# A change to a kernel

A Trainium2 kernel in raw Bass. Each change is traced through the code before it is run; then its result is given, and at the end why.

## The inputs

From the reference program:

~~~python
kernel_name = 'mk_metaformer_d2_conv_nchw256_r4_5c0ffc'
~~~

The reference program's inputs, by name, type and shape:

~~~text
x: float32 [4, 64, 56, 56]
L0_conv_conv1_w: float32 [16, 64]
L0_conv_bn_gamma: float32 [16]
L0_conv_bn_beta: float32 [16]
L0_conv_bn_mean: float32 [16]
L0_conv_bn_var: float32 [16]
L0_conv_conv2_w: float32 [196, 16]
L0_conv_conv2_b: float32 [196]
L0_ffn_gate_w: float32 [64, 16]
L0_ffn_gate_b: float32 [16]
L0_ffn_w1: float32 [16, 64, 128]
L0_ffn_w2: float32 [16, 64, 128]
L0_ffn_w3: float32 [16, 128, 64]
L1_conv_S1s: float32 [48, 64, 3, 3]
L1_conv_S2s: float32 [6, 72, 64]
L1_conv_U1s: float32 [6, 8, 64]
L1_conv_U2s: float32 [432, 64, 3, 3]
L1_conv_bias: float32 [64]
L1_ffn_U_i: float32 [64, 64]
L1_ffn_V_i: float32 [64, 64]
L1_ffn_b_i: float32 [64]
L1_ffn_U_f: float32 [64, 64]
L1_ffn_V_f: float32 [64, 64]
L1_ffn_b_f: float32 [64]
L1_ffn_U_c: float32 [64, 64]
L1_ffn_V_c: float32 [64, 64]
L1_ffn_b_c: float32 [64]
L1_ffn_U_o: float32 [64, 64]
L1_ffn_V_o: float32 [64, 64]
L1_ffn_b_o: float32 [64]
~~~

## The kernel

This version passes the check below. Parts that the changes do not touch are left out, as marked.

~~~python
import concourse.bass as bass
from concourse import mybir
from contextlib import ExitStack
F32 = mybir.dt.float32
F16 = mybir.dt.float16
I32 = mybir.dt.int32
U32 = mybir.dt.uint32
ACT = mybir.ActivationFunctionType
ALU = mybir.AluOpType
AX = mybir.AxisListType
B, C, H, W = 4, 64, 56, 56
Q = B // 2
TOK = Q * W
K7, PAD7 = 7, 3
G, GC, CR = 4, 16, 16
E, HID = 16, 128
TERMS, RANK = 6, 8
LR = TERMS * RANK
LK = 108
NK = TERMS * RANK * 9 // LK
HALF = W // 2
LN_C_EPS, LN_T_EPS, BN_EPS = 1e-6, 1e-5, 1e-5
RSQRT_MAGIC = 1597463007
NEWTON = 3
GSCALE, WSCALE = 1024.0, 64.0
O_MIN = 2.0 ** -24 - 1.0
GRID = 1.5 * 2.0 ** 13
CMHALF, C15, CONE, CZERO, CHALF = range(5)
LEAD = 4
LAG = 5
XN_ROWS = PAD7 + H + LEAD
N3_TOP = 4
N3_ROWS = N3_TOP + H + 3
X_ROWS = H + LAG
TAPS = [(i, j0, n) for i in range(K7) for j0, n in ((0, 4), (4, 3))]
NT = len(TAPS)
EG = 2
NG = E // EG
MEAN_AT = (0, 1)
CONV1_AT = 0
VAR_AT = (3, 4)
RSB_AT = (8, 9)
TAP_AT = [2, 5, 6, 7, 10, 14] + list(range(15, 23))
LEAD_TAP_AT = list(range(2, 2 + NT))
LOGIT_AT, DUP_AT = 11, 12
GATE_AT = ("12b", "13a", "14a", "14a", "15b", "16b", "17b", "18b", "19b")
DT_AT = 20
EX0, EXP = 23, 3
LEAD_DT_AT = EX0 + 2
CONV_AT = [EX0 + 1 + EXP * k for k in range(9)]
OUT3_AT, RES3_AT, OUT2_AT = 49, 50, 51
PRODUCTS = 3 + 2 * 3
SLOT = (1, 0, 2)
PRE1_AT = {6: (0,), 7: (1,), 13: (2,), 14: (3,), 15: (4,), 16: (5,), 17: (6,), 18: (7,), 19: (8,)}
PRE0_AT = {50: (0, 1), 51: (2, 3), 52: (4, 5), 53: (6, 7), 54: (8,)}
def build_program(nc, x, conv1_w, bn_gamma, bn_beta, bn_mean, bn_var, conv2_w, conv2_b, gate_w, gate_b,
                  w1, w2, w3, S1s, S2s, U1s, U2s, conv_bias, U_i, V_i, b_i, U_c, V_c, b_c, U_o, V_o, b_o, out):
    with ExitStack() as ctx:
        def sb(name, shape, dt=F32):
            return ctx.enter_context(nc.sbuf_tensor(name, shape, dt))
        def pb(name):
            return ctx.enter_context(nc.psum_tensor(name, [128, 512], F32))
        def sem(name):
            return ctx.enter_context(nc.semaphore(name))
        X = sb("X", [128, X_ROWS, Q, W])
        XN = sb("XN", [128, XN_ROWS, Q, W + 2 * PAD7])
        N3 = sb("N3", [128, N3_ROWS, Q, W + 2])
        SL = sb("SL", [128, 4, Q, W])
        XC = sb("XC", [128, 4, Q, W])
        SQ = sb("SQ", [128, 4, Q, W])
        VE = sb("VE", [TOK, 4, 2])
        RS_Y = sb("RS_Y", [TOK, 4, 2])
        RS_T = sb("RS_T", [TOK, 4, 2])
        RS_V = sb("RS_V", [TOK, 4, 2])
        RSE = sb("RSE", [TOK, 4, 2, C])
        RSB = sb("RSB", [128, 4, Q, W])
        CST = sb("CST", [128, 5])
        XN2 = sb("XN2", [128, TOK])
        XN4 = sb("XN4", [128, Q, W])
        RES3 = sb("RES3", [128, Q, W])
        RES4_NEXT = sb("RES4_NEXT", [128, Q, W])
        RES4 = sb("RES4", [128, Q, W])
        W1C = sb("W1C", [128, 3, 2, CR])
        REP = sb("REP", [33, 128])
        W2T = sb("W2T", [33, G * K7 * K7])
        BNV = sb("BNV", [CR, 4])
        BNT = sb("BNT", [CR, 4])
        BNS = sb("BNS", [CR, 2])
        BN = sb("BN", [96, 2])
        PM3 = sb("PM3", [96, 3, 2])
        PM = sb("PM", [128, 2])
        MHI = sb("MHI", [128, 1])
        MLO = sb("MLO", [128, 1])
        W2HI = sb("W2HI", [128, G * K7 * K7], F16)
        W2LO = sb("W2LO", [128, G * K7 * K7], F16)
        W2A = sb("W2A", [128, G * K7 * K7], F16)
        W2M = sb("W2M", [128, 2, G, K7 * K7], F16)
        WT = sb("WT", [128, K7 * K7, 2, G, GC], F16)
        RED = sb("RED", [128, TOK], F16)
        REDF = sb("REDF", [128, TOK])
        PROD = sb("PROD", [128, NT, 4 * TOK])
        WM = sb("WM", [128, 2, 2, E, HID], F16)
        W3 = sb("W3", [128, E, C])
        GW = sb("GW", [128, 2, E])
        GB = sb("GB", [1, 2, E])
        SEL = sb("SEL", [64, 2, E, HID], F16)
        DP = sb("DP", [64, TOK], F16)
        DH = sb("DH", [2 * E, TOK], F16)
        XS = sb("XS", [128, 2 * TOK], F16)
        XH = sb("XH", [128, 2 * TOK], F16)
        LG = sb("LG", [TOK, 2, E])
        MX = sb("MX", [TOK, 2, 8])
        NMX = sb("NMX", [TOK, 2])
        IX = sb("IX", [TOK, 2, 8], U32)
        IXF = sb("IXF", [TOK, 2, 8])
        EX = sb("EX", [TOK, 2, E])
        DM = sb("DM", [TOK, 2, 2, E])
        D1 = sb("D1", [TOK, 2, E])
        DS = sb("DS", [TOK, 2])
        DR = sb("DR", [TOK, 2])
        DD = sb("DD", [TOK, 2, E])
        IOTI = sb("IOTI", [TOK, E], I32)
        IOT = sb("IOT", [TOK, E])
        TH = sb("TH", [128, EG * 2 * TOK])
        UU = sb("UU", [128, EG * 2 * TOK])
        VV = sb("VV", [128, EG * 2 * TOK])
        HD = sb("HD", [128, EG, 2, TOK])
        S1 = sb("S1", [LR, C, 9])
        U1 = sb("U1", [LR, C])
        U2 = sb("U2", [LK, NK, C, 9])
        S2 = sb("S2", [LK, NK, C])
        WC = sb("WC", [128, 9, 128])
        CB = sb("CB", [128, 1])
        UW = sb("UW", [128, 2, 3, 2, C])
        VF = sb("VF", [128, 3, C])
        VH = sb("VH", [128, 3, C], F16)
        VW = sb("VW", [128, 3, 2, C], F16)
        VN = sb("VN", [128, 3, 2, C], F16)
        BW = sb("BW", [1, 3, 2, C])
        ONE = sb("ONE", [1, 2 * TOK])
        HIST = sb("HIST", [128, W, B])
        G4 = sb("G4", [128, B, 4])
        O5 = sb("O5", [128, 2, B, 5])
        HR5 = sb("HR5", [128, B, 5], F16)
        HL5 = sb("HL5", [128, B, 5], F16)
        OUT = sb("OUT", [128, Q, W])
        ID = sb("ID", [128, 128])
        IDUP = sb("IDUP", [128, 2, 128])
        MEAN = sb("MEAN", [128, 128])
        MEAN2 = sb("MEAN2", [128, 2])
        GATES = [pb(f"GATES{k}") for k in range(2)]
        CT = pb("CT")
        TAPB = pb("TAPB")
        H1B = pb("H1B")
        H2B = pb("H2B")
        DB = pb("DB")
        YB = pb("YB")
        ADD4 = CT[:, 0:16].rearrange("z (b k) -> z b k", k=4)
        CELL = CT[:, 16:32].rearrange("z (b k) -> z b k", k=4)
        TC5 = CT[:, 32:52].rearrange("z (b k) -> z b k", k=5)
        gates = [g[:, 0:HALF * B * 3].rearrange("z (t b k) -> z t b k", b=B, k=3) for g in GATES]
        def sems(names):
            return [sem(n) for n in names.split()]
        (ld_x, ld_rest, ld_w, ld_inv, ld_exp, set_pool, set_dve, set_pe, setup_step, mean_set, rep_set,
         wm_hi, wm_lo, lead_mean, lead_xc, lead_sq, lead_var, lead_ve, lead_rs, lead_rsb, lead_rsc, lead_xn) = sems(
            "ld_x ld_rest ld_w ld_inv ld_exp set_pool set_dve set_pe setup_step mean_set rep_set wm_hi wm_lo "
            "lead_mean lead_xc lead_sq lead_var lead_ve lead_rs lead_rsb lead_rsc lead_xn")
        (mean_done, xc_done, sq_done, var_done, ve_done, rs_step, rsb_done, rsc_done, xn_done, xn4_done) = norm_sems = sems(
            "mean_done xc_done sq_done var_done ve_done rs_step rsb_done rsc_done xn_done xn4_done")
        (conv1_done, relu_done, redlo_done, tap_done, prod_done, acc_step) = inv_sems = sems(
            "conv1_done relu_done redlo_done tap_done prod_done acc_step")
        (dup_done, logit_done, xhi_done, xslo_done, gat_step, ngmax_done, exp_done, dT_done, dp_step,
         h1_done, h2_done, tanh_done, u_done, v_done, db_done, hd_done, w3_done) = expert_sems = sems(
            "dup_done logit_done xhi_done xslo_done gat_step ngmax_done exp_done dT_done dp_step h1_done h2_done "
            "tanh_done u_done v_done db_done hd_done w3_done")
        (conv_done, slot3_done, res3_done, slot2_done, slot1_done, res4_done, res4n_done) = row_sems = sems(
            "conv_done slot3_done res3_done slot2_done slot1_done res4_done res4n_done")
        (pre0_done, pre1_done, gates_done, gact_done, o1_done, rec_done, hc_done, cell_done, tc_done, hr_done,
         h_done, hl_done, ocopy_done, oadd_done, ostored) = lstm_sems = sems(
            "pre0_done pre1_done gates_done gact_done o1_done rec_done hc_done cell_done tc_done hr_done h_done "
            "hl_done ocopy_done oadd_done ostored")
        N_X = 2 * Q
        ctx.enter_context(nc.allow_non_contiguous_dma(reason="small weights, transposed once"))
        block = ctx.enter_context(nc.Block())
        x_dram = x.rearrange("(q p) c h w -> p c q h w", p=2)
        out_v = out.rearrange("(q p) c h w -> p c h q w", p=2)
        def col(v):
            return v.rearrange("(a b) -> a b", b=1)
        def row(v):
            return v.rearrange("(a b) -> a b", a=1)
        def columns_twice(a):
            return a.unsqueeze(1).broadcast_to([a.shape[0], 2, a.shape[1]])
        halves = [slice(64 * p, 64 * p + 64) for p in range(2)]
        staged = [PROD[:, 5 * k:5 * k + 5, :].rearrange("z a b -> z (a b)")[:, 0:E * HID].rearrange("z (e n) -> z e n", e=E)
                  for k in range(2)]
        FIRST = LAG + 1
        def x_loads(a, b):
            return [(X[64 * p:64 * p + 64, a:b, q, :], x_dram[p, :, q, a:b, :]) for p in range(2) for q in range(Q)]
# ... lines 199 to 206 left out
        for p, h in enumerate(halves):
            w_loads += [(GW[h, p, :], gate_w), (GB[:, p, :], row(gate_b)), (CB[h, :], col(conv_bias))]
            w_loads += [(UW[h, p, k, :, :], columns_twice(u)) for k, u in enumerate((U_c, U_i, U_o))]
            w_loads += [(VF[h, k, :], v) for k, v in enumerate((V_c, V_i, V_o))]
        w_loads += [(BW[:, k, :, :], columns_twice(row(v))) for k, v in enumerate((b_c, b_i, b_o))]
        counted = norm_sems + inv_sems + expert_sems + row_sems + lstm_sems
        first_pass = (h1_done, h2_done, db_done, tanh_done, u_done, v_done, hd_done, w3_done)
        @block.sync
        def _(sp):
            for c in counted:
                sp.sem_inc(c, 16 if c is ostored else 1 + NG if c in first_pass else 1)
            sp.wait_ge(set_pool, 5)
            for dst, src in inv_loads:
                sp.dma_start(dst, src).then_inc(ld_inv, 16)
            for dst, src in exp_loads:
                sp.dma_start(dst, src).then_inc(ld_exp, 16)
            for dst, src in w_loads:
                sp.dma_start(dst, src).then_inc(ld_w, 16)
            for dst, src in x_loads(FIRST, H):
                sp.dma_start(dst, src).then_inc(ld_rest, 16)
            with sp.Fori(0, H) as r:
                sp.wait_ge(oadd_done, 1 + 2 * r + 2)
                for p in range(2):
                    sp.dma_start(out_v[p, :, r, :, :], OUT[64 * p:64 * p + 64, :, :]).then_inc(ostored, 16)
            sp.wait_ge(ostored, 16 + 32 * H)
        def tap_at(lstm):
            return TAP_AT if lstm else LEAD_TAP_AT
        def dt_at(lstm):
            return DT_AT if lstm else LEAD_DT_AT
        def tap_bank(g, lstm):
            return TAPB if lstm or g % 2 == 0 else GATES[1]
        def h1_bank(k, lstm):
            return H1B if lstm or k % 2 == 0 else CT
        def const(k, like):
            shape = list(like.shape)
            c = CST[0:shape[0], k:k + 1]
            for _ in range(len(shape) - 2):
                c = c.unsqueeze(1)
            return c.broadcast_to(shape)
        def keep(pool, dst, src):
            return pool.tensor_tensor(dst, src, const(CONE, src), ALU.mult)
        def rsqrt(pool, y, t, nv, v, done, base):
            pool.tensor_tensor(nv, v, const(CMHALF, v), ALU.mult).then_inc(done, 1)
            pool.tensor_scalar(y.bitcast(I32), v.bitcast(I32), -0.5, float(RSQRT_MAGIC), ALU.mult, ALU.add).then_inc(done, 1)
            n = 2
            for _ in range(NEWTON):
                pool.wait_ge(done, base + n)
                pool.tensor_tensor(t, y, y, ALU.mult).then_inc(done, 1)
                pool.wait_ge(done, base + n + 1)
                pool.tensor_tensor(t, t, nv, ALU.mult).then_inc(done, 1)
                pool.wait_ge(done, base + n + 2)
                pool.tensor_tensor(t, t, const(C15, t), ALU.add).then_inc(done, 1)
                pool.wait_ge(done, base + n + 3)
                pool.tensor_tensor(y, y, t, ALU.mult).then_inc(done, 1)
                n += 4
            pool.wait_ge(done, base + n)
            for k in range(2):
                pool.tensor_tensor(RSE[:, 2 * k:2 * k + 2], y[:, 2 * k:2 * k + 2].unsqueeze(3).broadcast_to([TOK, 2, 2, C]),
                                   const(CONE, RSE[:, 2 * k:2 * k + 2]), ALU.mult).then_inc(done, 1)
        RSN = 4 + 4 * NEWTON
        ACC = NT + 2
        def next_inputs(pool, j, lstm):
            pool.wait_ge(pre0_done, 1 + j)
            if lstm:
                pool.wait_ge(pre1_done, 1 + j - LAG + 1)
            pool.tensor_tensor(XN4[:, :, :], XC[:, 3], RSB[:, 3], ALU.mult).then_inc(xn4_done, 1)
        def out_half(pool, j, half, before):
            r = j - LAG
            ws = slice(half * HALF, (half + 1) * HALF)
            pool.wait_ge(h_done, 1 + r * W + (half + 1) * HALF)
            pool.wait_ge(ostored, 16 + 32 * r)
            for p in range(2):
                pool.wait_ge(*(before if p == 0 else (ocopy_done, 1 + 4 * r + 2 * half + 1)))
                h = HIST[64 * p:64 * p + 64, ws, :].rearrange("z w (q p) -> z p q w", p=2)[:, p]
                pool.tensor_tensor(OUT[64 * p:64 * p + 64, :, ws], h,
                                   CST[64 * p:64 * p + 64, CHALF:CHALF + 1].unsqueeze(1).broadcast_to([64, Q, HALF]),
                                   ALU.mult).then_inc(ocopy_done, 1)
            pool.wait_ge(ocopy_done, 1 + 4 * r + 2 * half + 2)
            pool.tensor_tensor(OUT[:, :, ws], OUT[:, :, ws], RES4[:, :, ws], ALU.add).then_inc(oadd_done, 1)
        def pool_row(pool, j, involution, lstm):
            if lstm:
                pool.wait_ge(res4n_done, 1 + j)
                pool.wait_ge(oadd_done, 1 + 2 * (j - LAG))
                keep(pool, RES4[:, :, :], RES4_NEXT[:, :, :]).then_inc(res4_done, 1)
            pool.wait_ge(ve_done, 1 + 2 * j + 2)
# ... lines 292 to 304 left out
            if involution:
                a = ACC * j
                for g, (_, _, n) in enumerate(TAPS):
                    if g:
                        pool.wait_ge(prod_done, 1 + NT * j + g + 1)
                        pool.wait_ge(acc_step, 1 + a + g - 1)
                        pool.tensor_tensor(PROD[:, 0, 0:n * TOK], PROD[:, 0, 0:n * TOK], PROD[:, g, 0:n * TOK],
                                           ALU.add).then_inc(acc_step, 1)
                    if g == NT // 2:
                        next_inputs(pool, j, lstm)
                pool.wait_ge(acc_step, 1 + a + NT - 1)
                pool.tensor_tensor(PROD[:, 0, 0:2 * TOK], PROD[:, 0, 0:2 * TOK], PROD[:, 0, 2 * TOK:4 * TOK],
                                   ALU.add).then_inc(acc_step, 1)
                pool.wait_ge(acc_step, 1 + a + NT)
                pool.tensor_tensor(PROD[:, 0, 0:TOK], PROD[:, 0, 0:TOK], PROD[:, 0, TOK:2 * TOK],
                                   ALU.add).then_inc(acc_step, 1)
                pool.wait_ge(acc_step, 1 + a + NT + 1)
                pool.tensor_tensor(PROD[:, 0, 0:TOK], PROD[:, 0, 0:TOK],
                                   X[:, j, :, :].rearrange("z q w -> z (q w)"), ALU.add).then_inc(acc_step, 1)
            if lstm:
                out_half(pool, j, 0, (acc_step, 1 + ACC * j + NT + 2) if involution else (xn4_done, 1 + j + 1))
# ... lines 326 to 336 left out
        def _(pool):
            pool.memset(W1C[:, :, :, :], 0.0).then_inc(set_pool, 1)
            pool.memset(W2T[:, :], 0.0).then_inc(set_pool, 1)
            pool.memset(GW[:, :, :], 0.0).then_inc(set_pool, 1)
            for k, v in ((CMHALF, -0.5), (C15, 1.5), (CONE, 1.0), (CZERO, 0.0), (CHALF, 0.5)):
                last = pool.memset(CST[:, k:k + 1], v)
            last.then_inc(set_pool, 1)
            pool.memset(UW[:, :, :, :, :], 0.0).then_inc(set_pool, 1)
            pool.memset(ID[:, :], 0.0).then_inc(set_pool, 1)
            pool.wait_ge(set_pool, 6)
            pool.affine_select(out=ID[:, :], in_=ID[:, :], compare_op=ALU.not_equal, fill=1.0, base=0,
                               pattern=[[-1, 128]], channel_multiplier=1).then_inc(set_pool, 1)
            pool.memset(PM3[:, :, :], 1.0).then_inc(set_pool, 1)
            pool.wait_ge(set_pool, 8)
            pool.affine_select(out=PM3[:, :, :], in_=PM3[:, :, :], compare_op=ALU.is_ge, fill=0.0, base=0,
                               pattern=[[-32, 3], [-CR, 2]], channel_multiplier=1).then_inc(set_pool, 1)
            pool.wait_ge(set_pool, 9)
            pool.affine_select(out=PM3[:, :, :], in_=PM3[:, :, :], compare_op=ALU.is_ge, fill=0.0, base=CR - 1,
                               pattern=[[32, 3], [CR, 2]], channel_multiplier=-1).then_inc(set_pool, 1)
            pool.iota(IOTI[:, :], pattern=[[1, E]], base=0, channel_multiplier=0).then_inc(set_pool, 1)
            pool.memset(SL[:, :, :, :], 0.0).then_inc(set_pool, 1)
            pool.memset(X[:, H:X_ROWS], 0.0).then_inc(set_pool, 1)
            pool.wait_ge(ld_x, 16 * N_X)
            pool.wait_ge(set_pool, 13)
            pool.tensor_copy(SL[:, 0], X[:, LEAD, :, :]).then_inc(lead_xn, 1)
            pool.wait_ge(ld_inv, 16 * len(inv_loads))
            pool.tensor_scalar(BNT[:, 0:1], BNV[:, 3:4], BN_EPS, None, ALU.add).then_inc(set_pool, 1)
            pool.memset(BNT[:, 1:2], -0.5).then_inc(set_pool, 1)
            pool.wait_ge(set_pool, 15)
            pool.tensor_tensor(BNT[:, 2:3], BNT[:, 0:1], BNT[:, 1:2], ALU.pow).then_inc(set_pool, 1)
            pool.wait_ge(lead_ve, 1)
            rsqrt(pool, RS_Y[:, :, :], RS_T[:, :, :], RS_V[:, :, :], VE[:, :, :], lead_rs, 0)
            pool.memset(N3[:, :, :, :], 0.0).then_inc(set_pool, 1)
            pool.wait_ge(lead_rsc, 2)
            pool.wait_ge(set_dve, 1)
            for i in range(LEAD):
                pool.tensor_tensor(XN[:, i + PAD7, :, PAD7:PAD7 + W], XC[:, i], RSB[:, i], ALU.mult).then_inc(lead_xn, 1)
            with pool.Fori(0, 1) as j:
                pool_row(pool, j, True, False)
            pool.wait_ge(ld_rest, 16 * N_X)
            with pool.Fori(1, LAG) as j:
                pool_row(pool, j, True, False)
            with pool.Fori(LAG, H) as j:
                pool_row(pool, j, True, True)
            with pool.Fori(H, H + LAG) as j:
                pool_row(pool, j, False, True)
        def act_fill(act, j, t, involution, lstm, experts):
            if t == MEAN_AT[1] + 1:
                act.wait_ge(xc_done, 1 + j + 1)
                act.activation(SQ[:, :, :, :], XC[:, :, :, :], ACT.Square).then_inc(sq_done, 1)
            if t == VAR_AT[1]:
                act.wait_ge(var_done, 1 + j + 1)
                act.wait_ge(rs_step, 1 + RSN * j)
                vb = H2B[0:TOK, 0:8].rearrange("z (s p) -> z s p", s=4)
                for k, eps in ((0, LN_C_EPS), (1, LN_T_EPS)):
                    act.activation(VE[:, k:4:2], vb[:, k:4:2], ACT.Copy, bias=eps).then_inc(ve_done, 1)
            for k in range(2):
                if t == RSB_AT[k]:
                    act.wait_ge(rsb_done, 1 + 2 * j + k + 1)
                    if k == 0:
                        act.wait_ge(xn4_done, 1 + j)
                    act.activation(RSB[:, 2 * k:2 * k + 2].rearrange("z s q w -> z (s q w)"),
                                   (H2B, YB)[k][:, 0:2 * TOK], ACT.Copy).then_inc(rsc_done, 1)
            if t == CONV1_AT and involution:
                act.wait_ge(conv1_done, 1 + j + 1)
                act.wait_ge(redlo_done, 1 + j)
                act.wait_ge(tap_done, 1 + NT * j)
                for dst, a in ((RED, 0), (REDF, 64)):
                    act.activation(dst[a:96, :], TAPB[a:96, 0:TOK], ACT.Relu, scale=BN[a:96, 0:1], bias=BN[a:96, 1:2])\
                        .then_inc(relu_done, 1)
            if t == DUP_AT + 1:
                act.wait_ge(dup_done, 1 + j + 1)
                act.activation(XS[0:64, :], H1B[0:64, 0:2 * TOK], ACT.Copy).then_inc(xhi_done, 1)
                act.activation(XH[64:128, :], H1B[64:128, 0:2 * TOK], ACT.Copy).then_inc(xhi_done, 1)
            if t == LOGIT_AT + 3:
                act.wait_ge(ngmax_done, 1 + j + 1)
                for p in range(2):
                    act.activation(EX[:, p, :], LG[:, p, :], ACT.Exp, bias=NMX[:, p:p + 1]).then_inc(exp_done, 1)
            if t == dt_at(lstm):
                act.wait_ge(dT_done, 1 + j + 1)
                act.wait_ge(db_done, 1 + NG * j)
                for dst in (DP, DH):
                    act.activation(dst[0:2 * E, :], DB[0:2 * E, 0:TOK], ACT.Copy).then_inc(dp_step, 1)
            k, r = divmod(t - EX0, EXP)
            if r == 0 and 0 <= k < NG and experts:
                act.wait_ge(h1_done, 1 + NG * j + k + 1)
                if not lstm:
                    act.wait_ge(u_done, 1 + NG * j + k)
                act.activation(TH[:, :], h1_bank(k, lstm)[:, 0:EG * 2 * TOK], ACT.Tanh, scale=0.5 / WSCALE)\
                    .then_inc(tanh_done, 1)
        def act_row(act, j, involution, lstm, experts=True):
            for t in range(W):
                if lstm:
                    n = (j - LAG) * W + t
                    c, w = divmod(t, HALF)
                    act.wait_ge(gates_done, 1 + n + 1)
                    act.activation(G4[:, :, 1:4], gates[c][:, w, :, :], ACT.Tanh, scale=1 / GSCALE).then_inc(gact_done, 1)
                    act.wait_ge(cell_done, 1 + n + 1)
                    act.activation(TC5[:, :, 0:4:3], CELL[:, :, 2:3].broadcast_to([128, B, 2]), ACT.Tanh, scale=0.5)\
                        .then_inc(tc_done, 1)
                act_fill(act, j, t, involution, lstm, experts)
        @block.scalar
        def _(act):
            for dst, src in x_loads(0, FIRST):
                act.dma_start(dst, src).then_inc(ld_x, 16)
            act.wait_ge(lead_xc, 1)
            act.activation(SQ[:, :, :, :], XC[:, :, :, :], ACT.Square).then_inc(lead_sq, 1)
            act.wait_ge(lead_var, 1)
            act.activation(VE[:, :, :], H2B[0:TOK, 0:8].rearrange("z (s p) -> z s p", s=4), ACT.Copy, bias=LN_C_EPS)\
                .then_inc(lead_ve, 1)
            act.wait_ge(lead_rsb, 1)
            for k in range(2):
                act.activation(RSB[:, 2 * k:2 * k + 2].rearrange("z s q w -> z (s q w)"), (H2B, YB)[k][:, 0:2 * TOK],
                               ACT.Copy).then_inc(lead_rsc, 1)
            act.wait_ge(ld_exp, 16 * len(exp_loads))
            for k in range(2):
                act.activation(WM[:, k, 0], staged[k], ACT.Copy, scale=WSCALE).then_inc(wm_hi, 1)
            act.wait_ge(set_dve, 3)
            with act.Fori(0, 1) as j:
                act_row(act, j, True, False, experts=False)
            with act.Fori(1, LAG) as j:
                act_row(act, j, True, False)
            with act.Fori(LAG, H) as j:
                act_row(act, j, True, True)
            with act.Fori(H, H + LAG) as j:
                act_row(act, j, False, True)
        def window(row_j, i, j0, n):
            a = XN[:, row_j + i, :, j0:j0 + W]
            return bass.AP(a.tensor, a.offset, [a.ap[0], [1, n], a.ap[1], a.ap[2]])
        GAT = len(GATE_AT)
        def gating(dve, j, k):
# ... lines 468 to 471 left out
            if k == 0:
                dve.wait_ge(logit_done, 1 + j + 1)
                dve.tensor_copy(LG[:, :, :], logits)
                for p in range(2):
                    last = dve.max(MX[:, p, :], logits[:, p, :])
            elif k == 1:
                dve.tensor_scalar(NMX[:, :], MX[:, :, 0], -1.0, None, ALU.mult).then_inc(ngmax_done, 1)
                for p in range(2):
                    last = dve.max_index(IX[:, p, :], MX[:, p, :], LG[:, p, :])
            elif k == 2:
                last = dve.tensor_copy(IXF[:, :, :], IX[:, :, :])
            elif k == 3:
                last = dve.tensor_tensor(DM[:, :, :, :], IOT[:, :].unsqueeze(1).unsqueeze(1).broadcast_to(pair),
                                         IXF[:, :, 0:2].rearrange("z p m -> z m p").unsqueeze(3).broadcast_to(pair),
                                         ALU.is_equal)
            elif k == 4:
                dve.wait_ge(exp_done, 1 + 2 * j + 2)
                last = dve.tensor_tensor(DM[:, :, :, :], DM[:, :, :, :], EX[:, :, :].unsqueeze(1).broadcast_to(pair),
                                         ALU.mult)
            elif k == 5:
                last = dve.tensor_tensor(D1[:, :, :], DM[:, 0], DM[:, 1], ALU.add)
            elif k == 6:
                last = dve.tensor_reduce(DS[:, :], D1[:, :, :], AX.X, ALU.add)
            elif k == 7:
                last = dve.reciprocal(DR[:, :], DS[:, :])
# ... lines 497 to 500 left out
        def digits_rest(dve, j):
            dve.wait_ge(xhi_done, 1 + 2 * j + 2)
            dve.tensor_tensor(XS[64:128, :], H1B[64:128, 0:2 * TOK], XH[64:128, :], ALU.subtract).then_inc(xslo_done, 1)
        def dve_fill_a(dve, j, t, involution, lstm, experts):
            if t == MEAN_AT[1] + 1:
# ... lines 506 to 525 left out
            if r == 2 and 0 <= k < NG:
                dve.wait_ge(tanh_done, 1 + NG * j + k + 1)
                dve.wait_ge(v_done, 1 + NG * j + k)
                dve.scalar_tensor_tensor(out=UU[:, :], in0=TH[:, :], scalar=1.0, in1=h1_bank(k, lstm)[:, 0:EG * 2 * TOK],
                                         op0=ALU.add, op1=ALU.mult).then_inc(u_done, 1)
            if r == 0 and 0 <= k - 1 < NG:
                dve.wait_ge(h2_done, 1 + NG * j + k)
# ... lines 533 to 541 left out
        def dve_fill_b(dve, j, t, involution, lstm):
            if t == CONV1_AT + 1 and involution:
                dve.wait_ge(relu_done, 1 + 2 * j + 2)
                dve.tensor_tensor(RED[64:96, :], REDF[64:96, :], RED[64:96, :], ALU.subtract).then_inc(redlo_done, 1)
            for k in range(GAT):
                if GATE_AT[k] == f"{t}b":
                    gating(dve, j, k)
            if t == dt_at(lstm) + 1:
                dve.wait_ge(dp_step, 1 + 3 * j + 2)
                dve.tensor_tensor(DP[32:64, :], DB[0:32, 0:TOK], DH[:, :], ALU.subtract).then_inc(dp_step, 1)
        def dve_end(dve, j, t, experts):
            if t == OUT3_AT:
                dve.wait_ge(conv_done, 1 + j + 1)
                dve.wait_ge(res4n_done, 1 + j + 1)
                dve.scalar_tensor_tensor(out=SL[:, 3], in0=TAPB[:, 0:TOK].rearrange("z (q w) -> z q w", q=Q),
                                         scalar=CB[:, 0:1], in1=RES3[:, :, :], op0=ALU.add, op1=ALU.add)\
                    .then_inc(slot3_done, 1)
            if t == RES3_AT:
                dve.wait_ge(slot3_done, 1 + j + 1)
                dve.tensor_copy(RES3[:, :, :], SL[:, 2]).then_inc(res3_done, 1)
            if t == OUT2_AT:
                dve.wait_ge(w3_done, 1 + NG * (j + 1))
                dve.wait_ge(res3_done, 1 + j + 1)
                if experts:
                    dve.tensor_tensor(SL[:, 2], SL[:, 1], YB[:, 0:TOK].rearrange("z (q w) -> z q w", q=Q), ALU.add)\
                        .then_inc(slot2_done, 1)
                else:
                    dve.tensor_copy(SL[:, 2], SL[:, 1]).then_inc(slot2_done, 1)
        def dve_row(dve, j, involution, lstm, experts=True):
            for t in range(W):
                n = (j - LAG) * W + t if lstm else None
                dve_fill_a(dve, j, t, involution, lstm, experts)
                if lstm:
                    dve.wait_ge(gact_done, 1 + n + 1)
                    dve.wait_ge(hc_done, 1 + n)
                    dve.tensor_tensor_scan(CELL.rearrange("z b k -> z (b k)"), G4[:, :, :].rearrange("z b k -> z (b k)"),
                                           ADD4.rearrange("z b k -> z (b k)"), 0.0, op0=ALU.mult, op1=ALU.add)\
                        .then_inc(cell_done, 1)
                    dve.tensor_scalar(O5[:, :, :, 1:5:3],
                                      G4[:, :, 3:4].unsqueeze(1).broadcast_to([128, 2, B, 2]),
                                      O_MIN, 1.0, ALU.max, ALU.add).then_inc(o1_done, 1)
                    dve.wait_ge(o1_done, 1 + n + 1)
                    dve.reciprocal(O5[:, 1, :, 3], O5[:, 1, :, 1]).then_inc(rec_done, 1)
                dve_fill_b(dve, j, t, involution, lstm)
                dve_end(dve, j, t, experts)
                if lstm:
                    dve.wait_ge(tc_done, 1 + n + 1)
                    tc5 = TC5.rearrange("z b k -> z (b k)")
                    dve.tensor_tensor_scan(HR5[:, :, :].rearrange("z b k -> z (b k)"), O5[:, 0].rearrange("z b k -> z (b k)"),
                                           tc5, 0.0, op0=ALU.mult, op1=ALU.add).then_inc(hr_done, 1)
                    dve.wait_ge(rec_done, 1 + n + 1)
                    dve.tensor_tensor_scan(HL5[:, :, :].rearrange("z b k -> z (b k)"), O5[:, 1].rearrange("z b k -> z (b k)"),
                                           tc5, 0.0, op0=ALU.mult, op1=ALU.add).then_inc(hl_done, 1)
                    dve.tensor_tensor(HIST[:, t, :], O5[:, 1, :, 1], TC5[:, :, 0], ALU.mult).then_inc(h_done, 1)
                    dve.wait_ge(h_done, 1 + n + 1)
                    dve.scalar_tensor_tensor(out=ADD4[:, :, 2], in0=HIST[:, t, :], scalar=0.5, in1=CELL[:, :, 2],
                                             op0=ALU.mult, op1=ALU.mult).then_inc(hc_done, 1)
                    if t == EX0:
                        dve.wait_ge(ocopy_done, 1 + 4 * (j - LAG))
                    if t == W - 3:
                        dve.wait_ge(ocopy_done, 1 + 4 * (j - LAG) + 2)
        @block.vector
        def _(dve):
            step = [0]
            def link(ins):
                step[0] += 1
                ins.then_inc(setup_step, 1)
                dve.wait_ge(setup_step, step[0])
# ... lines 610 to 617 left out
            dve.memset(XN[:, PAD7:, :, 0:PAD7], 0.0)
            dve.memset(XN[:, PAD7:, :, PAD7 + W:], 0.0).then_inc(set_dve, 1)
            dve.wait_ge(lead_mean, 1)
            dve.tensor_tensor(XC[:, :, :, :], X[:, 0:LEAD], H1B[:, 0:4 * TOK].rearrange("z (s q w) -> z s q w", s=4, q=Q),
                              ALU.subtract).then_inc(lead_xc, 1)
            for tile_, v in ((REP, 0.0), (PM, 1.0), (MHI, 0.0), (MLO, 0.0), (RED, 1.0), (ONE, 1.0)):
                link(dve.memset(tile_[:], v))
            dve.wait_ge(ld_inv, 16 * len(inv_loads))
            dve.wait_ge(set_pool, 16)
            link(dve.tensor_tensor(BNS[:, 0:1], BNV[:, 0:1], BNT[:, 2:3], ALU.mult))
            link(dve.tensor_tensor(BNT[:, 3:4], BNS[:, 0:1], BNV[:, 2:3], ALU.mult))
            link(dve.tensor_tensor(BNS[:, 1:2], BNV[:, 1:2], BNT[:, 3:4], ALU.subtract))
            link(dve.tensor_copy(REP[0:CR, 0:96].rearrange("z (a o) -> z a o", a=6),
                                 ID[0:CR, 0:CR].unsqueeze(1).broadcast_to([CR, 6, CR])))
            dve.memset(REP[32:33, 96:98], 1.0).then_inc(rep_set, 1)
            for p, h in enumerate(halves):
                for rep in (1, 2):
                    link(dve.tensor_copy(W1C[h, rep, p, :], W1C[h, 0, p, :]))
            link(dve.tensor_reduce(PM[0:96, :], PM3[:, :, :].rearrange("z r p -> z p r"), AX.X, ALU.add))
            link(dve.memset(MHI[0:32, :], 1.0))
            link(dve.memset(MHI[64:97, :], 1.0))
# ... lines 639 to 641 left out
            link(dve.tensor_copy(BN[:, :], DB[0:96, 256:258]))
            link(dve.tensor_copy(W2HI[:, :], DB[:, 0:G * K7 * K7]))
            link(dve.tensor_tensor(W2LO[:, :], DB[:, 0:G * K7 * K7], W2HI[:, :], ALU.subtract))
            link(dve.tensor_scalar(W2A[:, :], W2HI[:, :], MHI[:, 0:1], None, ALU.mult))
            link(dve.scalar_tensor_tensor(out=W2A[:, :], in0=W2LO[:, :], scalar=MLO[:, 0:1], in1=W2A[:, :],
                                          op0=ALU.mult, op1=ALU.add))
            for p in range(2):
                link(dve.tensor_scalar(W2M[:, p].rearrange("z g k -> z (g k)"), W2A[:, :], PM[:, p:p + 1], None, ALU.mult))
            for p in range(2):
                for g in range(G):
                    link(dve.tensor_copy(WT[:, :, p, g, :],
                                         W2M[:, p, g, :].unsqueeze(2).broadcast_to([128, K7 * K7, GC])))
            for tile_, v in ((DP, 0.0), (RES3, 0.0), (HIST, 0.0), (G4, 0.0), (O5, 0.0), (HR5, 0.0), (HL5, 0.0),
                             (WC, 0.0), (IDUP, 0.0)):
                link(dve.memset(tile_[:], v))
            link(dve.memset(O5[:, :, :, 2:3], -1.0))
            link(dve.tensor_copy(IOT[:, :], IOTI[:, :]))
            for p, h in enumerate(halves):
                for m in range(2):
                    link(dve.tensor_copy(IDUP[h, p, 64 * m:64 * m + 64], ID[h, h]))
            dve.wait_ge(ld_w, 16 * len(w_loads))
            for k, a in enumerate((GSCALE, 0.5 * GSCALE, 0.5 * GSCALE)):
                link(dve.tensor_scalar(UW[:, :, k], UW[:, :, k], a, None, ALU.mult))
                link(dve.tensor_scalar(BW[:, k], BW[:, k], a, None, ALU.mult))
            dve.wait_ge(wm_hi, 2)
            for k in range(2):
                dve.scalar_tensor_tensor(out=WM[:, k, 1], in0=staged[k], scalar=WSCALE, in1=WM[:, k, 0],
                                         op0=ALU.mult, op1=ALU.subtract).then_inc(wm_lo, 1)
            dve.wait_ge(set_pe, 2)
            for h in halves:
                link(dve.tensor_scalar(WC[h, 0:8, h], H1B[0:64, 0:8 * C].rearrange("z (k c) -> z k c", k=8),
                                       1.0 / (2 * TERMS), None, ALU.mult))
                dve.tensor_scalar(WC[h, 8, h], H2B[0:64, 0:C], 1.0 / (2 * TERMS), None, ALU.mult).then_inc(set_dve, 1)
            dve.wait_ge(wm_lo, 2)
            with dve.Fori(0, 1) as j:
                dve_row(dve, j, True, False, experts=False)
            for a in (0, 32):
                link(dve.tensor_copy(SEL[a:a + 2 * E, :, :, :].rearrange("z p e n -> z (p e) n"),
                                     ID[a:a + 2 * E, a:a + 2 * E].unsqueeze(2).broadcast_to([2 * E, 2 * E, HID])))
            link(dve.tensor_scalar(W3[:, :, :], W3[:, :, :], 0.5 / (WSCALE * WSCALE), None, ALU.mult))
            for k, a in enumerate((0.5 * GSCALE, 0.25 * GSCALE, 0.25 * GSCALE)):
                link(dve.tensor_scalar(VF[:, k, :], VF[:, k, :], a, None, ALU.mult))
            link(dve.tensor_copy(VH[:, :, :], VF[:, :, :]))
            for m in range(2):
                link(dve.tensor_copy(VW[0:64, :, m, :], VF[0:64, :, :]))
                link(dve.tensor_tensor(VW[64:128, :, m, :], VF[64:128, :, :], VH[64:128, :, :], ALU.subtract))
            dve.tensor_scalar(VN[:, :, :, :], VW[:, :, :, :], -1.0, None, ALU.mult).then_inc(set_dve, 1)
            dve.wait_ge(set_dve, 4)
            with dve.Fori(1, LAG) as j:
                dve_row(dve, j, True, False)
            dve.wait_ge(u_done, 1 + NG * LAG)
            link(dve.memset(CT[:, 0:52], 0.0))
            link(dve.memset(ADD4[:, :, 0:2], 1.0))
            dve.memset(TC5[:, :, 1:3], GRID).then_inc(set_dve, 1)
            dve.wait_ge(set_dve, 5)
            with dve.Fori(LAG, H) as j:
                dve_row(dve, j, True, True)
            with dve.Fori(H, H + LAG) as j:
                dve_row(dve, j, False, True)
        def prefill(pe, c, k):
            bw = BW[:, :, :, :].rearrange("z k m c -> z k (m c)")
            uw = UW[:, :, :, :, :].rearrange("z p k m c -> z p k (m c)")
            n = HALF * B
            if k < 3:
                return pe.matmul(gates[c].rearrange("z t b k -> z (t b) k")[:, :, SLOT[k]], bw[0:1, k], ONE[0:1, 0:n],
                                 start=(k == 0), stop=False, skip_group_check=True)
            p, g = divmod(k - 3, 3)
            return pe.matmul(gates[c].rearrange("z t (q p) k -> z p q t k", p=2)[:, p, :, :, SLOT[g]], uw[:, p, g],
                             XN4[:, :, c * HALF:(c + 1) * HALF], start=False, stop=False, skip_group_check=True)
        RS_BANKS = (H2B, YB)
        def variances(pe, a, b):
            for k in range(a, b):
                last = pe.matmul(H2B[0:TOK, 2 * k:2 * k + 2], SQ[:, k].rearrange("z q w -> z (q w)"), MEAN2[:, :],
                                 start=True, stop=True, skip_group_check=True)
            return last
        def spread_rs(pe, a, b):
            for k in range(a, b):
                last = pe.matmul(RS_BANKS[k // 2][:, (k % 2) * TOK:(k % 2 + 1) * TOK], RSE[:, k].rearrange("z p c -> z (p c)"),
                                 ID[0:TOK, 0:TOK], start=True, stop=True, skip_group_check=True)
            return last
        def pe_fill(pe, j, t, involution, lstm, experts):
# ... lines 723 to 756 left out
            if lstm:
                for k in PRE1_AT.get(t, ()):
                    if k == 0:
                        pe.wait_ge(gact_done, 1 + (j - LAG) * W)
                    last = prefill(pe, 1, k)
                    if k == PRODUCTS - 1:
                        last.then_inc(pre1_done, 1)
            if t == dt_at(lstm):
                pe.wait_ge(gat_step, 1 + GAT * (j + 1))
# ... lines 766 to 826 left out
            for k in PRE0_AT.get(t, ()):
                if k == 0:
                    pe.wait_ge(xn4_done, 1 + j + 1)
                    if lstm:
                        pe.wait_ge(gact_done, 1 + (j - LAG) * W + HALF)
                last = prefill(pe, 0, k)
                if k == PRODUCTS - 1:
                    last.then_inc(pre0_done, 1)
        def spread_weights(pe, k, m):
            for p in range(2):
                last = pe.matmul(DB[:, (2 * m + p) * TOK:(2 * m + p + 1) * TOK], SEL[:, p, EG * k + m, :], DP[:, :],
                                 start=(m == 0 and p == 0), stop=True, skip_group_check=True)
            return last
        def expert_in(pe, bank, which, k):
            for m in range(EG):
                for part in range(2):
                    last = pe.matmul(bank[:, m * 2 * TOK:(m + 1) * 2 * TOK], WM[:, which, part, EG * k + m, :], XS[:, :],
                                     start=(m == 0 and part == 0), stop=(part == 1), skip_group_check=True)
            return last
        def pe_row(pe, j, involution, lstm, experts=True):
            for t in range(W):
                if lstm:
                    n = (j - LAG) * W + t
                    c, w = divmod(t, HALF)
                    for wt, h, done in ((VN, HR5[:, :, 2], hr_done), (VW, HL5[:, :, 4], hl_done)):
                        pe.wait_ge(done, 1 + n)
                        for g in range(3):
                            last = pe.matmul(gates[c][:, w, :, SLOT[g]], wt[:, g].rearrange("z m c -> z (m c)"), h,
                                             start=False, stop=True, skip_group_check=True)
                    last.then_inc(gates_done, 1)
                pe_fill(pe, j, t, involution, lstm, experts)
        @block.tensor
        def _(pe):
            pe.wait_ge(mean_set, 1)
            pe.wait_ge(ld_x, 16 * N_X)
            pe.matmul(H1B[:, 0:4 * TOK], MEAN[:, :], X[:, 0:LEAD].rearrange("z s q w -> z (s q w)"), start=True, stop=True)\
                .then_inc(lead_mean, 1)
            pe.wait_ge(lead_sq, 1)
            variances(pe, 0, LEAD).then_inc(lead_var, 1)
            pe.wait_ge(set_pool, 7)
            pe.wait_ge(lead_rs, RSN)
            spread_rs(pe, 0, LEAD).then_inc(lead_rsb, 1)
            pe.wait_ge(rep_set, 1)
            pe.matmul(DB[:, 0:G * K7 * K7], REP[:, :], W2T[:, :], start=True, stop=True, skip_group_check=True)
            pe.matmul(DB[0:96, 256:258], REP[0:CR, 0:96], BNS[:, :], start=True, stop=True, skip_group_check=True)\
                .then_inc(set_pe, 1)
            pe.wait_ge(ld_w, 16 * len(w_loads))
            pe.wait_ge(lead_xc, 1)
            pe.wait_ge(lead_rsc, 2)
            for k in range(9):
                bank, a = (H1B, C * k) if k < 8 else (H2B, 0)
                o = bank[0:64, a:a + C]
                last = pe.matmul(o, S1[:, :, k], U1[:, :], start=True, stop=False, skip_group_check=True)
                for m in range(NK):
                    last = pe.matmul(o, U2[:, m, :, k], S2[:, m, :], start=False, stop=(m == NK - 1), skip_group_check=True)
            last.then_inc(set_pe, 1)
            pe.wait_ge(set_dve, 3)
            pe.wait_ge(lead_xn, 1 + LEAD)
            with pe.Fori(0, 1) as j:
                pe_row(pe, j, True, False, experts=False)
            pe.wait_ge(set_dve, 4)
            with pe.Fori(1, LAG) as j:
                pe_row(pe, j, True, False)
            with pe.Fori(LAG, H) as j:
                pe_row(pe, j, True, True)
            with pe.Fori(H, H + LAG) as j:
                pe_row(pe, j, False, True)
_INS = ["x", "L0_conv_conv1_w", "L0_conv_bn_gamma", "L0_conv_bn_beta", "L0_conv_bn_mean", "L0_conv_bn_var",
# ... lines 895 to 898 left out
def kernel(**inputs):
# ... lines 900 to 905 left out
    for name in _INS:
        a = _np.ascontiguousarray(inputs[name])
        arrays[f"in_{name}_dram"] = a
        args.append(nc.dram_tensor(f"in_{name}_dram", a.shape, _mybir.dt.from_np(a.dtype), kind="ExternalInput").ap())
    args.append(nc.dram_tensor("out_0_dram", (B, C, H, W), F32, kind="ExternalOutput").ap())
# ... lines 911 to 914 left out
~~~

## The check

Each version is built for the chip and then run in the instruction-level simulator with its race detector on. The run must end, and the outputs must be finite and agree with the reference within bounds. A version can fail by a data race, a semaphore race, a deadlock, NaN or inf, wrong values, a read of memory that it has not written, or a refusal by the build. The simulator fills memory that was never written with NaN and refuses most reads of bytes that still belong to an earlier tile. The race detector takes semaphore waits and drains, with what follows from them, as order. Queue order serves between TensorE's matmuls and transposes, except in the row-tile case below; on another engine it does not order a compute instruction's write after an earlier compute instruction's read, whatever the distance. It also counts as data races, when nothing orders them, two engines on one PSUM bank and 32-partition quadrant, reads included; two matmuls from different row tiles of one tiling mode into one bank and quadrant; and two Pool instructions in which different Q7 cores both read or both write the same 16 partitions, the cores being counted from each operand's start partition. A wait on an engine's compute instruction covers its earlier compute instructions. Most reads of SBUF or PSUM bytes last written under another tensor's name are refused, padding included.

## Change 1, to the kernel above

~~~diff
--- before.py
+++ after.py
@@ -23,8 +23,6 @@
 RSQRT_MAGIC = 1597463007
 NEWTON = 3
 GSCALE, WSCALE = 1024.0, 64.0
-O_MIN = 2.0 ** -24 - 1.0
-GRID = 1.5 * 2.0 ** 13
 CMHALF, C15, CONE, CZERO, CHALF = range(5)
 LEAD = 4
 LAG = 5
@@ -135,14 +133,12 @@
         VF = sb("VF", [128, 3, C])
         VH = sb("VH", [128, 3, C], F16)
         VW = sb("VW", [128, 3, 2, C], F16)
-        VN = sb("VN", [128, 3, 2, C], F16)
         BW = sb("BW", [1, 3, 2, C])
         ONE = sb("ONE", [1, 2 * TOK])
         HIST = sb("HIST", [128, W, B])
         G4 = sb("G4", [128, B, 4])
-        O5 = sb("O5", [128, 2, B, 5])
-        HR5 = sb("HR5", [128, B, 5], F16)
-        HL5 = sb("HL5", [128, B, 5], F16)
+        HHI = sb("HHI", [128, B], F16)
+        HLO = sb("HLO", [128, B], F16)
         OUT = sb("OUT", [128, Q, W])
         ID = sb("ID", [128, 128])
         IDUP = sb("IDUP", [128, 2, 128])
@@ -157,7 +153,8 @@
         YB = pb("YB")
         ADD4 = CT[:, 0:16].rearrange("z (b k) -> z b k", k=4)
         CELL = CT[:, 16:32].rearrange("z (b k) -> z b k", k=4)
-        TC5 = CT[:, 32:52].rearrange("z (b k) -> z b k", k=5)
+        TC = CT[:, 32:36]
+        HP = CT[:, 36:40]
         gates = [g[:, 0:HALF * B * 3].rearrange("z (t b k) -> z t b k", b=B, k=3) for g in GATES]
         def sems(names):
             return [sem(n) for n in names.split()]
@@ -175,10 +172,10 @@
             "tanh_done u_done v_done db_done hd_done w3_done")
         (conv_done, slot3_done, res3_done, slot2_done, slot1_done, res4_done, res4n_done) = row_sems = sems(
             "conv_done slot3_done res3_done slot2_done slot1_done res4_done res4n_done")
-        (pre0_done, pre1_done, gates_done, gact_done, o1_done, rec_done, hc_done, cell_done, tc_done, hr_done,
-         h_done, hl_done, ocopy_done, oadd_done, ostored) = lstm_sems = sems(
-            "pre0_done pre1_done gates_done gact_done o1_done rec_done hc_done cell_done tc_done hr_done h_done "
-            "hl_done ocopy_done oadd_done ostored")
+        (pre0_done, pre1_done, gates_done, gact_done, hc_done, cell_done, tc_done, hhi_done, hp_done,
+         h_done, hlo_done, ocopy_done, oadd_done, ostored) = lstm_sems = sems(
+            "pre0_done pre1_done gates_done gact_done hc_done cell_done tc_done hhi_done hp_done h_done "
+            "hlo_done ocopy_done oadd_done ostored")
         N_X = 2 * Q
         ctx.enter_context(nc.allow_non_contiguous_dma(reason="small weights, transposed once"))
         block = ctx.enter_context(nc.Block())
@@ -432,8 +429,7 @@
                     act.wait_ge(gates_done, 1 + n + 1)
                     act.activation(G4[:, :, 1:4], gates[c][:, w, :, :], ACT.Tanh, scale=1 / GSCALE).then_inc(gact_done, 1)
                     act.wait_ge(cell_done, 1 + n + 1)
-                    act.activation(TC5[:, :, 0:4:3], CELL[:, :, 2:3].broadcast_to([128, B, 2]), ACT.Tanh, scale=0.5)\
-                        .then_inc(tc_done, 1)
+                    act.activation(TC, CELL[:, :, 2], ACT.Tanh, scale=0.5).then_inc(tc_done, 1)
                 act_fill(act, j, t, involution, lstm, experts)
         @block.scalar
         def _(act):
@@ -577,22 +573,16 @@
                     dve.tensor_tensor_scan(CELL.rearrange("z b k -> z (b k)"), G4[:, :, :].rearrange("z b k -> z (b k)"),
                                            ADD4.rearrange("z b k -> z (b k)"), 0.0, op0=ALU.mult, op1=ALU.add)\
                         .then_inc(cell_done, 1)
-                    dve.tensor_scalar(O5[:, :, :, 1:5:3],
-                                      G4[:, :, 3:4].unsqueeze(1).broadcast_to([128, 2, B, 2]),
-                                      O_MIN, 1.0, ALU.max, ALU.add).then_inc(o1_done, 1)
-                    dve.wait_ge(o1_done, 1 + n + 1)
-                    dve.reciprocal(O5[:, 1, :, 3], O5[:, 1, :, 1]).then_inc(rec_done, 1)
                 dve_fill_b(dve, j, t, involution, lstm)
                 dve_end(dve, j, t, experts)
                 if lstm:
                     dve.wait_ge(tc_done, 1 + n + 1)
-                    tc5 = TC5.rearrange("z b k -> z (b k)")
-                    dve.tensor_tensor_scan(HR5[:, :, :].rearrange("z b k -> z (b k)"), O5[:, 0].rearrange("z b k -> z (b k)"),
-                                           tc5, 0.0, op0=ALU.mult, op1=ALU.add).then_inc(hr_done, 1)
-                    dve.wait_ge(rec_done, 1 + n + 1)
-                    dve.tensor_tensor_scan(HL5[:, :, :].rearrange("z b k -> z (b k)"), O5[:, 1].rearrange("z b k -> z (b k)"),
-                                           tc5, 0.0, op0=ALU.mult, op1=ALU.add).then_inc(hl_done, 1)
-                    dve.tensor_tensor(HIST[:, t, :], O5[:, 1, :, 1], TC5[:, :, 0], ALU.mult).then_inc(h_done, 1)
+                    for dst, done in ((HHI[:, :], hhi_done), (HP, hp_done)):
+                        dve.scalar_tensor_tensor(out=dst, in0=G4[:, :, 3], scalar=1.0, in1=TC,
+                                                 op0=ALU.add, op1=ALU.mult).then_inc(done, 1)
+                    dve.wait_ge(hp_done, 1 + n + 1)
+                    dve.tensor_tensor(HLO[:, :], HP, HHI[:, :], ALU.subtract).then_inc(hlo_done, 1)
+                    dve.tensor_copy(HIST[:, t, :], HP).then_inc(h_done, 1)
                     dve.wait_ge(h_done, 1 + n + 1)
                     dve.scalar_tensor_tensor(out=ADD4[:, :, 2], in0=HIST[:, t, :], scalar=0.5, in1=CELL[:, :, 2],
                                              op0=ALU.mult, op1=ALU.mult).then_inc(hc_done, 1)
@@ -651,10 +641,9 @@
                 for g in range(G):
                     link(dve.tensor_copy(WT[:, :, p, g, :],
                                          W2M[:, p, g, :].unsqueeze(2).broadcast_to([128, K7 * K7, GC])))
-            for tile_, v in ((DP, 0.0), (RES3, 0.0), (HIST, 0.0), (G4, 0.0), (O5, 0.0), (HR5, 0.0), (HL5, 0.0),
+            for tile_, v in ((DP, 0.0), (RES3, 0.0), (HIST, 0.0), (G4, 0.0), (HHI, 0.0), (HLO, 0.0),
                              (WC, 0.0), (IDUP, 0.0)):
                 link(dve.memset(tile_[:], v))
-            link(dve.memset(O5[:, :, :, 2:3], -1.0))
             link(dve.tensor_copy(IOT[:, :], IOTI[:, :]))
             for p, h in enumerate(halves):
                 for m in range(2):
@@ -684,15 +673,14 @@
             link(dve.tensor_copy(VH[:, :, :], VF[:, :, :]))
             for m in range(2):
                 link(dve.tensor_copy(VW[0:64, :, m, :], VF[0:64, :, :]))
-                link(dve.tensor_tensor(VW[64:128, :, m, :], VF[64:128, :, :], VH[64:128, :, :], ALU.subtract))
-            dve.tensor_scalar(VN[:, :, :, :], VW[:, :, :, :], -1.0, None, ALU.mult).then_inc(set_dve, 1)
+                last = dve.tensor_tensor(VW[64:128, :, m, :], VF[64:128, :, :], VH[64:128, :, :], ALU.subtract)
+            last.then_inc(set_dve, 1)
             dve.wait_ge(set_dve, 4)
             with dve.Fori(1, LAG) as j:
                 dve_row(dve, j, True, False)
             dve.wait_ge(u_done, 1 + NG * LAG)
             link(dve.memset(CT[:, 0:52], 0.0))
-            link(dve.memset(ADD4[:, :, 0:2], 1.0))
-            dve.memset(TC5[:, :, 1:3], GRID).then_inc(set_dve, 1)
+            dve.memset(ADD4[:, :, 0:2], 1.0).then_inc(set_dve, 1)
             dve.wait_ge(set_dve, 5)
             with dve.Fori(LAG, H) as j:
                 dve_row(dve, j, True, True)
@@ -848,10 +836,10 @@
                 if lstm:
                     n = (j - LAG) * W + t
                     c, w = divmod(t, HALF)
-                    for wt, h, done in ((VN, HR5[:, :, 2], hr_done), (VW, HL5[:, :, 4], hl_done)):
+                    for h, done in ((HHI[:, :], hhi_done), (HLO[:, :], hlo_done)):
                         pe.wait_ge(done, 1 + n)
                         for g in range(3):
-                            last = pe.matmul(gates[c][:, w, :, SLOT[g]], wt[:, g].rearrange("z m c -> z (m c)"), h,
+                            last = pe.matmul(gates[c][:, w, :, SLOT[g]], VW[:, g].rearrange("z m c -> z (m c)"), h,
                                              start=False, stop=True, skip_group_check=True)
                     last.then_inc(gates_done, 1)
                 pe_fill(pe, j, t, involution, lstm, experts)
~~~

### Trace

1. Hunks in order.
 - Constants `O_MIN` and `GRID` go.
 - SBUF: `VN`, `O5`, `HR5`, `HL5` go; `HHI` and `HLO`, both [128,4] F16, come.
 - Bank CT: `TC5` (columns 32:52) becomes `TC` (32:36) and `HP` (36:40).
 - Semaphores: `o1_done`, `rec_done`, `hr_done`, `hl_done` go; `hhi_done`, `hp_done`, `hlo_done` come.
 - ACT writes one tanh into `TC`.
 - DVE: the clamp, the reciprocal, two scans and the `tensor_tensor` into `HIST` go. Two `scalar_tensor_tensor`, one subtract and one copy come.
 - Setup: memsets change, `VW` carries the fourth `set_dve` increment, and the `ADD4` memset carries the fifth.
 - PE: both matmul groups use `VW`, with `HHI` and then `HLO`.

2. Names. The tuple holds 14 semaphores: pre0, pre1, gates, gact, hc, cell, tc, hhi, hp, h, hlo, ocopy, oadd, ostored. The string lists the same 14 in the same order. `counted` includes `lstm_sems`, so each new one starts with +1 from SP. No printed line still uses a removed name. Parts of `dve_fill_a`, `gating`, `kernel`, `pe_fill` and `pool_row` are left out, so uses there cannot be read.

3. Setup counts. `set_dve` gets 1 after the `XN` memsets and 2 from the `WC` loop, which makes 3. It then gets 1 from `last.then_inc(set_dve, 1)`, which makes 4, and 1 from the `ADD4` memset, which makes 5. The waits ask for 1, 3, 4 and 5.
 Is the m=0 subtract, now without `link`, left uncovered? It writes `VW[64:128, :, 0, :]`, and the m=1 instructions write index 1 only. `VF` and `VH` were finished by links. The wait for 4 is met by the later m=1 subtract, which covers the m=0 one. PE waits `set_dve` 4 before row 1 and reads `VW` only from row LAG. This closes.

4. First-trip contents. `HHI` and `HLO` get linked memsets to 0.0 before the third `set_dve` increment, which PE awaits. At n=0 PE waits `hhi_done >= 1` and `hlo_done >= 1`, which SP's increment meets. Could DVE's own increment meet that wait instead? DVE's n=0 write needs `tc_done` 2, hence `cell_done` 2, `gact_done` 2 and `gates_done` 2, and that last one comes from the very matmuls behind the wait. So only SP can. The `hp_done` wait at n=0 asks for 2, which needs SP's and DVE's increments together.

5. `HHI` written while PE still reads it? PE at step n reads h of step n-1 and attaches `gates_done` to its last matmul. Before writing `HHI`, DVE waits `tc_done >= n+2`, which follows ACT's wait on `cell_done`, the scan's wait on `gact_done`, and ACT's `gates_done` wait. For n=0, n=1 (values 3) and the last, n=56·56-1=3135 (values 3137), the chain is the same. PE's reads are over first. `HLO` is written later still, under the same chain.

6. `G4` is now read later in the step than before. Can ACT overwrite columns 1:4 for n+1 while the two `scalar_tensor_tensor` read column 3? ACT waits `gates_done >= n+3`. PE issues that group only after `wait_ge(hlo_done, 1 + n + 1)`, and the increment that meets it belongs to the subtract, which stands behind both readers on DVE. A wait on a compute instruction covers its engine's earlier compute instructions, so the overwrite is ordered.

7. DVE-internal dependencies. `HHI`, then `HP`, then `wait_ge(hp_done, 1 + n + 1)`: the wait covers both. The subtract reads `HP` and `HHI`, and the copy reads `HP`. Then `wait_ge(h_done, 1 + n + 1)` covers the subtract and the copy, so `HP` at n+1 cannot overwrite bytes still being read. The `ADD4` write reads `HIST[:, t, :]` after that same wait, and the scan's earlier read of `ADD4` is covered too. The next scan waits `hc_done >= n+2`, so `CELL` is no longer being read by the `ADD4` instruction when it is overwritten.

8. Bank CT between ACT and DVE. The Trainium skill's PSUM page says ScalarE and VectorE on one bank and quadrant collide even at disjoint columns, so `HP` matters although its columns are its own. In LSTM rows ACT touches CT only between its `cell_done` wait and the `tc_done` increment. In that window DVE runs `dve_fill_b` and `dve_end`, whose printed operands are SBUF, DB, TAPB and YB. The scan before it is covered by `cell_done`. All new CT accesses follow `wait_ge(tc_done, 1 + n + 1)`. ACT's next CT access waits for the next scan, behind `HP`'s accesses and the `ADD4` write. In LSTM rows `h1_bank` returns H1B, so PE stays out of CT there. At row LAG, `wait_ge(u_done, 1 + NG * LAG)` still precedes the CT memset.

9. Operand rules. The skill's PSUM page allows one PSUM tensor input per VectorE instruction and requires 4-byte writes there. `G4` with `TC` is SBUF with PSUM; `HP` with `HHI` is PSUM with SBUF; the copy reads one PSUM operand. `HP` is written as fp32, while the fp16 results go to SBUF. All shapes are [128,4], and `TC` matches `CELL[:, :, 2]`. Both matmul operands are fp16, with [128,128] weights and a moving operand of four columns, as the target `gates[c][:, w, :, SLOT[g]]` wants.

10. Waits lost with the removed block. The `o1_done` wait also held `dve_fill_b` and `dve_end` behind `dve_fill_a` of the same t. Does anything in them rely on it? In rows with `lstm` False that wait never ran, yet the printed fills have waits of their own: `relu_done`, `dp_step`, `conv_done`, `res4n_done`, `slot3_done`, `w3_done`, `res3_done`. The head of `gating` is left out, and what it waits on cannot be read. Across different t, `tc_done` covers `dve_fill_a` of that step through the scan, and `hp_done` covers everything in the b and end fills, more than the removed `rec_done` did.

11. PSUM gates bank. PE at step n writes `gates[c]` after `hhi_done >= n+1`, an increment made behind `tc_done` of step n-1 and hence behind ACT's gate read. No collision appears. `HIST` still respects the unchanged `ocopy_done` waits at t=EX0 and t=W-3, and `out_half` still waits `h_done`, now raised by the copy.

12. Values. Before, `HIST` held (max(o, O_MIN)+1)·tanh; now it holds (o+1)·tanh, different only at the clamp. The clamp guarded the reciprocal, which is gone. `HHI` is the fp16 rounding of the product, and `HLO` the fp16 rounding of what remains, some 22 bits together. `VW` holds the high part of V in rows 0:64 and the remainder in 64:128, with h present in both halves, so `VW`·`HHI` plus `VW`·`HLO` gives V·h. The sign flip in `VN` went with the old negative operand. At setup `ADD4[:, :, 0:2]` is still 1.0 and the rest 0.0, so the scan starts as before.

13. Weighing. No fault is found in printed lines. The riskiest new access is the late `G4[:, :, 3]` read against ACT's next tanh, closed by PE's `pe.wait_ge(done, 1 + n)` on `hlo_done`. Next is `HP` in CT beside ACT, closed by the `tc_done` and `cell_done` waits. The remaining doubt lies in the unprinted fills. The forecast is a pass.

Verdict before the run: it passes the check (chance of passing: 93 in 100).

### Result

The version passed the check. It also gave the right result on a Trainium2 chip.

## Why change 1 passed

A near version failed with a data race:

~~~text
RaceCondition: Single-core race (core 0)
WRITE(G4) without proper synchronization with prior op READ(G4) which is DVE instruction #354, but this WRITE is only synchronized with DVE instructions through #353.
Prior Instruction I-2522 : DVE TensorScalarPtr out=[dt.float32@HIST_set:[[224, 128], [1, 4]]] in=[dt.float32@G4_set+3:[[16, 128], [4, 4]], 1, dt.float32@CT_set+32:[[512, 128], [1, 4]]] op0=AluOpType.add reverse0=False op1=AluOpType.mult reverse1=False apply_transpose=False is_tensor_scalar_addr=False is_scalar_tensor_tensor=True is_tensor_tensor_scan=False negate_second_output=False  update:S[h_done]++1
[cut]
~~~

From that version to this one:

~~~diff
--- before.py
+++ after.py
@@ -583,6 +583,5 @@
                     dve.wait_ge(hp_done, 1 + n + 1)
                     dve.tensor_tensor(HLO[:, :], HP, HHI[:, :], ALU.subtract).then_inc(hlo_done, 1)
-                    dve.scalar_tensor_tensor(out=HIST[:, t, :], in0=G4[:, :, 3], scalar=1.0, in1=TC,
-                                             op0=ALU.add, op1=ALU.mult).then_inc(h_done, 1)
+                    dve.tensor_copy(HIST[:, t, :], HP).then_inc(h_done, 1)
                     dve.wait_ge(h_done, 1 + n + 1)
                     dve.scalar_tensor_tensor(out=ADD4[:, :, 2], in0=HIST[:, t, :], scalar=0.5, in1=CELL[:, :, 2],
~~~

The place that could most easily break is the end-of-step read of `G4[:, :, 3]` against ACT's next tanh into `G4[:, :, 1:4]`. ACT waits only `gates_done`; PE raises that for step n+1 after `pe.wait_ge(done, 1 + n)` on `hlo_done`, so ACT is ordered behind DVE's `HLO` subtract of step n and whatever stands earlier on DVE. In this version both end-of-step readers of `G4`, the `scalar_tensor_tensor` into `HHI` and into `HP`, stand before that subtract. The instruction after it, `dve.tensor_copy(HIST[:, t, :], HP)`, reads `HP` only.

The near version computed `HIST` there by a third `scalar_tensor_tensor` with `in0=G4[:, :, 3]`, incrementing `h_done`. The message names that read as instruction #354 and says the write of `G4` is synchronized only through #353. That #353 is the subtract is likely, from the order printed; the writer as ACT's tanh is likely too, since the message is cut.

The rule comes from the check and the message: a semaphore wait on an engine's compute instruction covers that instruction and the engine's earlier compute instructions, and a later read is not ordered by it. The Trainium skill's overview agrees that engines synchronize only through semaphores. The simulator passed this version, and the given result says the chip run was right as well.

The trace in hindsight. The forecast was right. Step 6 decided it: it put both readers ahead of the subtract that raises `hlo_done`, exactly the order the near version lacked. Step 7 showed the copy reading `HP` rather than `G4`. Recounted: 14 semaphores, `set_dve` 3, 4 and 5, and a last n of 3135 all hold. No step's conclusion is false, but step 8's list of printed operands passes over `logits`, which `gating` reads in `dve_fill_b` at `12b` and whose bank is not printed. Step 10 rested partly on left-out lines of `gating` and of the fills. The clean race check settles both doubts, and that the version was built at all settles step 2's doubt about leftover uses of removed names.

To carry over. When a change moves a compute instruction's read later on one engine, check that it still stands at or before the compute instruction whose increment releases the other engine's next overwrite, since of that engine's compute a wait covers only that instruction and earlier ones.
